# Reordering the FFN/SSM overlap across all engines, with a new PSUM bank assignment for batch 1

A Trainium2 kernel in raw Bass, reviewed for correctness before it was run.

## The reference

~~~python
import numpy as np
import jax
import jax.numpy as jnp
def _softmax(x, axis=-1):
    return jax.nn.softmax(x, axis=axis)
def _gelu(x):
    return jax.nn.gelu(x, approximate=True)
def _silu(x):
    return jax.nn.silu(x)
def _sigmoid(x):
    return jax.nn.sigmoid(x)
def _layernorm(x, axis=-1, eps=1e-05):
    m = jnp.mean(x, axis=axis, keepdims=True)
    v = jnp.var(x, axis=axis, keepdims=True)
    return (x - m) / jnp.sqrt(v + eps)
def _scatter_add(tgt, idx, src, axis=0):
    return tgt.at[idx].add(src)
def _segment_sum(src, seg, n):
    return jax.ops.segment_sum(src, seg, n)
kernel_name = 'mk_prb_d1_jaxref_r8_228753'
def setup_inputs(seed: int=0):
    np.random.seed(seed)
    _w = jnp.asarray
    def _L0_attn_setup():
        import jax, jax.numpy as jnp
        import numpy as np
        DIM = 256
        H = 32
        N = 128
        G = 1
        K = 4
        HID = 512
        P = HID // H
        CHUNK = 32
        EPS = 1e-06
        DT_MIN, DT_MAX = (0.001, 0.1)
        def _causal_conv_silu(xBC, w, bias):
            b, s, c = xBC.shape
            xp = jnp.pad(xBC, ((0, 0), (K - 1, 0), (0, 0)))
            y = sum((xp[:, k:k + s, :] * w[:, k] for k in range(K))) + bias
            return jax.nn.silu(y)
        def _chunked_scan(x, dt, A, B, C, D):
            b, s, h, p = x.shape
            n = B.shape[-1]
            nc, L = (s // CHUNK, CHUNK)
            xc = x.reshape(b, nc, L, h, p)
            dtc = dt.reshape(b, nc, L, h)
            Bc = B.reshape(b, nc, L, n)
            Cc = C.reshape(b, nc, L, n)
            dA = dtc * A
            dA_cs = jnp.cumsum(dA, axis=2)
            seg = dA_cs[:, :, :, None, :] - dA_cs[:, :, None, :, :]
            mask = jnp.tril(jnp.ones((L, L), bool))[None, None, :, :, None]
            decay = jnp.exp(jnp.where(mask, seg, -jnp.inf))
            CB = jnp.einsum('bcln,bcsn->bcls', Cc, Bc)
            y_intra = jnp.einsum('bcls,bclsh,bcsh,bcshp->bclhp', CB, decay, dtc, xc)
            decay_states = jnp.exp(dA_cs[:, :, -1:, :] - dA_cs)
            states = jnp.einsum('bclh,bclh,bclhp,bcln->bchpn', decay_states, dtc, xc, Bc)
            dA_chunk = dA_cs[:, :, -1, :]
            def step(prev, inp):
                st, dec = inp
                new = prev * jnp.exp(dec)[:, :, None, None] + st
                return (new, prev)
            init = jnp.zeros((b, h, p, n), x.dtype)
            _, prev_states = jax.lax.scan(step, init, (jnp.moveaxis(states, 1, 0), jnp.moveaxis(dA_chunk, 1, 0)))
            prev_states = jnp.moveaxis(prev_states, 0, 1)
            y_inter = jnp.einsum('bcln,bclh,bchpn->bclhp', Cc, jnp.exp(dA_cs), prev_states)
            y = (y_intra + y_inter).reshape(b, s, h, p)
            return y + x * D[None, None, :, None]
        key = jax.random.key(seed)
        ks = jax.random.split(key, 8)
        b, s = (2, 256)
        d_in = 2 * HID + 2 * G * N + H
        conv_dim = HID + 2 * G * N
        return {'x': jax.random.normal(ks[0], (b, s, DIM), jnp.float32), 'W_in': jax.random.normal(ks[1], (d_in, DIM), jnp.float32) / np.sqrt(DIM), 'conv_w': jax.random.normal(ks[2], (conv_dim, K), jnp.float32) / np.sqrt(K), 'conv_b': jnp.zeros((conv_dim,), jnp.float32), 'dt_bias': jnp.zeros((H,), jnp.float32), 'A_log': jnp.log(jax.random.uniform(ks[3], (H,), jnp.float32, 1.0, 16.0)), 'D': jnp.ones((H,), jnp.float32), 'norm_w': jnp.ones((HID,), jnp.float32), 'W_out': jax.random.normal(ks[4], (DIM, HID), jnp.float32) / np.sqrt(HID)}
    _L0_attn_in = _L0_attn_setup()
    def _L0_ffn_setup():
        import jax, jax.numpy as jnp
        import numpy as np
        B, S, H, I = (1, 64, 256, 768)
        def _quantized_matmul(x, w, scale):
            wq = w.astype(jnp.float8_e4m3fn).astype(x.dtype)
            y = jnp.einsum('bsi,io->bso', x, wq)
            return y * scale
        key = jax.random.key(seed)
        ks = jax.random.split(key, 7)
        return {'x': jax.random.normal(ks[0], (B, S, H), dtype=jnp.float32), 'gate_w': jax.random.normal(ks[1], (H, I), dtype=jnp.float32) * 0.02, 'up_w': jax.random.normal(ks[2], (H, I), dtype=jnp.float32) * 0.02, 'down_w': jax.random.normal(ks[3], (I, H), dtype=jnp.float32) * 0.02, 'gate_scale': jax.random.uniform(ks[4], (I,), dtype=jnp.float32, minval=0.5, maxval=1.5), 'up_scale': jax.random.uniform(ks[5], (I,), dtype=jnp.float32, minval=0.5, maxval=1.5), 'down_scale': jax.random.uniform(ks[6], (H,), dtype=jnp.float32, minval=0.5, maxval=1.5)}
    _L0_ffn_in = _L0_ffn_setup()
    _d = {'L0_attn_x': _L0_attn_in['x'], 'L0_attn_W_in': _L0_attn_in['W_in'], 'L0_attn_conv_w': _L0_attn_in['conv_w'], 'L0_attn_conv_b': _L0_attn_in['conv_b'], 'L0_attn_dt_bias': _L0_attn_in['dt_bias'], 'L0_attn_A_log': _L0_attn_in['A_log'], 'L0_attn_D': _L0_attn_in['D'], 'L0_attn_norm_w': _L0_attn_in['norm_w'], 'L0_attn_W_out': _L0_attn_in['W_out'], 'L0_ffn_gate_w': _L0_ffn_in['gate_w'], 'L0_ffn_up_w': _L0_ffn_in['up_w'], 'L0_ffn_down_w': _L0_ffn_in['down_w'], 'L0_ffn_gate_scale': _L0_ffn_in['gate_scale'], 'L0_ffn_up_scale': _L0_ffn_in['up_scale'], 'L0_ffn_down_scale': _L0_ffn_in['down_scale']}
    _x0 = _d['L0_attn_x']
    _d['L0_attn_x'] = jax.random.normal(jax.random.fold_in(jax.random.key(seed), 1), (2, 512, 256), dtype=_x0.dtype)
    del _x0
    return _d
def reference(L0_attn_x, L0_attn_W_in, L0_attn_conv_w, L0_attn_conv_b, L0_attn_dt_bias, L0_attn_A_log, L0_attn_D, L0_attn_norm_w, L0_attn_W_out, L0_ffn_gate_w, L0_ffn_up_w, L0_ffn_down_w, L0_ffn_gate_scale, L0_ffn_up_scale, L0_ffn_down_scale):
    def _L0_attn_ref(x, W_in, conv_w, conv_b, dt_bias, A_log, D, norm_w, W_out):
        import jax, jax.numpy as jnp
        import numpy as np
        DIM = 256
        H = 32
        N = 128
        G = 1
        K = 4
        HID = 512
        P = HID // H
        CHUNK = 32
        EPS = 1e-06
        DT_MIN, DT_MAX = (0.001, 0.1)
        def _causal_conv_silu(xBC, w, bias):
            b, s, c = xBC.shape
            xp = jnp.pad(xBC, ((0, 0), (K - 1, 0), (0, 0)))
            y = sum((xp[:, k:k + s, :] * w[:, k] for k in range(K))) + bias
            return jax.nn.silu(y)
        def _chunked_scan(x, dt, A, B, C, D):
            b, s, h, p = x.shape
            n = B.shape[-1]
            nc, L = (s // CHUNK, CHUNK)
            xc = x.reshape(b, nc, L, h, p)
            dtc = dt.reshape(b, nc, L, h)
            Bc = B.reshape(b, nc, L, n)
            Cc = C.reshape(b, nc, L, n)
            dA = dtc * A
            dA_cs = jnp.cumsum(dA, axis=2)
            seg = dA_cs[:, :, :, None, :] - dA_cs[:, :, None, :, :]
            mask = jnp.tril(jnp.ones((L, L), bool))[None, None, :, :, None]
            decay = jnp.exp(jnp.where(mask, seg, -jnp.inf))
            CB = jnp.einsum('bcln,bcsn->bcls', Cc, Bc)
            y_intra = jnp.einsum('bcls,bclsh,bcsh,bcshp->bclhp', CB, decay, dtc, xc)
            decay_states = jnp.exp(dA_cs[:, :, -1:, :] - dA_cs)
            states = jnp.einsum('bclh,bclh,bclhp,bcln->bchpn', decay_states, dtc, xc, Bc)
            dA_chunk = dA_cs[:, :, -1, :]
            def step(prev, inp):
                st, dec = inp
                new = prev * jnp.exp(dec)[:, :, None, None] + st
                return (new, prev)
            init = jnp.zeros((b, h, p, n), x.dtype)
            _, prev_states = jax.lax.scan(step, init, (jnp.moveaxis(states, 1, 0), jnp.moveaxis(dA_chunk, 1, 0)))
            prev_states = jnp.moveaxis(prev_states, 0, 1)
            y_inter = jnp.einsum('bcln,bclh,bchpn->bclhp', Cc, jnp.exp(dA_cs), prev_states)
            y = (y_intra + y_inter).reshape(b, s, h, p)
            return y + x * D[None, None, :, None]
        b, s, _ = x.shape
        zxbcdt = x @ W_in.T
        z, xBC, dt = jnp.split(zxbcdt, [HID, 2 * HID + 2 * G * N], axis=-1)
        xBC = _causal_conv_silu(xBC, conv_w, conv_b)
        xs, B, C = jnp.split(xBC, [HID, HID + G * N], axis=-1)
        A = -jnp.exp(A_log)
        dt = jnp.clip(jax.nn.softplus(dt + dt_bias), DT_MIN, DT_MAX)
        xs = xs.reshape(b, s, H, P)
        y = _chunked_scan(xs, dt, A, B, C, D).reshape(b, s, HID)
        y = y * jax.nn.silu(z)
        y = y * jax.lax.rsqrt(jnp.mean(y * y, axis=-1, keepdims=True) + EPS) * norm_w
        return y @ W_out.T
    def _L0_ffn_ref(x, gate_w, up_w, down_w, gate_scale, up_scale, down_scale):
        import jax, jax.numpy as jnp
        import numpy as np
        B, S, H, I = (1, 64, 256, 768)
        def _quantized_matmul(x, w, scale):
            wq = w.astype(jnp.float8_e4m3fn).astype(x.dtype)
            y = jnp.einsum('bsi,io->bso', x, wq)
            return y * scale
        gate = jax.nn.silu(_quantized_matmul(x, gate_w, gate_scale))
        up = _quantized_matmul(x, up_w, up_scale)
        fuse = gate * up
        return _quantized_matmul(fuse, down_w, down_scale)
    x = L0_attn_x
    xn = _layernorm(x, axis=-1)
    x = x + _L0_attn_ref(xn, L0_attn_W_in, L0_attn_conv_w, L0_attn_conv_b, L0_attn_dt_bias, L0_attn_A_log, L0_attn_D, L0_attn_norm_w, L0_attn_W_out) + _L0_ffn_ref(xn, L0_ffn_gate_w, L0_ffn_up_w, L0_ffn_down_w, L0_ffn_gate_scale, L0_ffn_up_scale, L0_ffn_down_scale)
    return x
_drawn_inputs = setup_inputs
def setup_inputs(seed=0):
    import zlib
    import numpy as np
    out = dict(_drawn_inputs(seed))
    spreads = {'L0_attn_conv_b': (0.0, 0.8),
     'L0_attn_dt_bias': (0.0, 2.0),
     'L0_attn_D': (1.0, 0.6),
     'L0_attn_norm_w': (1.0, 0.6)}
    factors = {'L0_ffn_gate_scale': 7.642,
     'L0_ffn_up_scale': 8.0,
     'L0_ffn_down_scale': 8.0,
     'L0_attn_A_log': 4.207}
    for name, (base, spread) in spreads.items():
        noise = np.random.default_rng([zlib.crc32(name.encode()), seed]).standard_normal(out[name].shape)
        drawn = base * np.exp(spread * noise) if base else spread * noise
        out[name] = jnp.asarray(drawn.astype(out[name].dtype))
    for name, factor in factors.items():
        out[name] = (out[name] * factor).astype(out[name].dtype)
    return out
~~~

## The kernel before

This version passed the check below.

Parts that the change does not touch are left out, as marked.

~~~python
from contextlib import ExitStack
import concourse.bass as bass
from concourse import mybir
ALU = mybir.AluOpType
ACT = mybir.ActivationFunctionType
F32 = mybir.dt.float32
F32R = mybir.dt.float32r
BF16 = mybir.dt.bfloat16
U32 = mybir.dt.uint32
P = 128
LC = 64
NS = 128
HP = 16
LN_EPS = 1e-5
RMS_EPS = 1e-6
DT_MIN, DT_MAX = 0.001, 0.1
EXPONENT = 0x7F800000
E4M3_MIN_NORMAL = 2.0 ** -6
ROUND_TO_E4M3 = 1.5 * 2.0 ** 20
CONV_ORDER = (4, 5, 0, 1, 2, 3)
FFN0 = range(0, 12)
FFN1 = range(12, 24)
BANKS = [
    [("xn_0", 0), ("w_c0", 0), ("conv_3", 0), ("xn_0", 1), ("dt", 1), ("dtok", 1), ("csT", 1)]
    + [("xtok", n) for n in range(8)],
    [("xn_1", 0), ("w_c1", 0), ("cs", 0), ("xn_1", 1), ("cs", 1)] + [("btcb", n) for n in range(8)],
    [("w_b0", 0), ("dt", 0), ("dtok", 0), ("csT", 0)] + [("gu", k) for k in FFN0 if k % 2]
    + [("s", c) for c in range(16) if c % 8 != 7],
    [("w_b1", 0), ("conv_4", 0), ("z_0", 0), ("conv_4", 1), ("conv_1", 1), ("z_0", 1), ("z_3", 1)]
    + [("inter", n) for n in range(8)],
    [("w_a0", 0), ("conv_5", 0), ("z_1", 0), ("conv_5", 1), ("conv_2", 1), ("z_1", 1)] + [("y", n) for n in range(8)],
    [("w_a1", 0), ("conv_0", 0), ("z_2", 0), ("conv_0", 1), ("conv_3", 1), ("z_2", 1)] + [("out", n) for n in range(8)],
    [("wo_0", 0), ("conv_1", 0), ("z_3", 0)] + [("gu", k) for k in FFN0 if k % 2 == 0] + [("gu", k) for k in FFN1],
    [("wo_1", 0), ("conv_2", 0)] + [("down", h) for h in range(4)],
]
def number_jobs():
    found = {}
    for k, users in enumerate(BANKS):
        before, fills = None, 0
        for job in users:
            fills += job[0] not in ("inter", "down")
            found[job] = k, before, fills
            before = job
    return found
def mamba_and_ffn_block(nc, x, w_in, conv_w, conv_b, dt_bias, a_log, d_skip, norm_w, w_out,
                        gate_w, up_w, down_w, gate_scale, up_scale, down_scale, out):
    NB, S, DIM = x.shape
    H = a_log.shape[0]
    HID = norm_w.shape[0]
    CONV = conv_w.shape[0]
    I = gate_w.shape[1]
    TAPS = conv_w.shape[1]
    NT = S // P
    NN = NB * NT
    NC = S // LC
    KT = DIM // P
    NM = HID // P
    NV = CONV // P
    NI = I // P
    NG = H // 2
    GM = NG // NM
    SH = S // 2
    NP = NI * 2 * NB
    JOB = number_jobs()
    with ExitStack() as ctx:
        def sb(name, shape, dt=F32):
            return ctx.enter_context(nc.sbuf_tensor(name, shape, dt))
        def sem(name):
            return ctx.enter_context(nc.semaphore(name))
        bank = [ctx.enter_context(nc.psum_tensor(f"bank{i}", [P, 512], F32)) for i in range(8)]
        cs_dram = nc.dram_tensor("cs_scratch", [NB, H, S], F32).ap()
# ... lines 72 to 213 left out
        def _(sp):
# ... lines 215 to 230 left out
            sp.dma_start(down_nat.rearrange("p (k i) -> p k i", i=DIM),
                         down_w.rearrange("(k p) i -> p k i", p=P)).then_inc(down_in, 16)
            with nc.allow_non_contiguous_dma(reason="small parameters"):
                for m in range(NM):
# ... lines 235 to 241 left out
            def store_cs(b):
                sp.wait_ge(csT_ready, b + 1)
                sp.dma_start(cs_dram[b], csT[:, :]).then_inc(cs_stored, 16)
            def spread_cs(n):
                b, t = divmod(n, NT)
# ... lines 247 to 252 left out
                elif n == 1:
                    wait_filled(sp, "wo_1")
                    sp.wait_ge(ffn_q_ready, 3)
                for j in range(2):
                    src = bass.AP(tensor=cs_dram.tensor, offset=(b * H + j) * S + t * P,
# ... lines 258 to 275 left out
        def _(pool):
# ... lines 277 to 287 left out
            pool.affine_select(out=suffix[:, :], in_=suffix[:, :], compare_op=ALU.is_ge, fill=0.0, base=-1,
                               pattern=[[-1, P]], channel_multiplier=1).then_inc(masks_step, 1)
            def reciprocal_std(b):
                pool.wait_ge(var_ready, b + 1)
                pool.wait_ge(half_ready, 1)
                pool.tensor_tensor(rstd[:, :], var_eps[:, :], minus_half[:, :], ALU.pow).then_inc(rstd_ready, 1)
            def round_weights(i, nat, q, arrived):
                pool.wait_ge(magic_ready, i + 1)
                pool.wait_ge(arrived, 16)
                pool.tensor_tensor(nat, nat, magic[i % 2], ALU.add).then_inc(added, 1)
                pool.wait_ge(added, i + 1)
                pool.tensor_tensor(q[:, :, :].rearrange("p k i -> p (k i)"), nat, magic[i % 2],
                                   ALU.subtract).then_inc(ffn_q_ready, 1)
            def segments(n):
                b, t = divmod(n, NT)
                pool.wait_ge(cs_spread[n % 3], 32 * (n // 3 + 1))
                pool.wait_ge(cs_s_ready, 4 * (b + 1))
                for part in range(2):
# ... lines 306 to 308 left out
                    pool.tensor_tensor(seg, at_s.unsqueeze(3).broadcast_to([P, NG // 2, 2, LC]), seg,
                                       ALU.subtract).then_inc(seg_ready, 1)
            def decayed_x(n):
                b, t = divmod(n, NT)
                pool.wait_ge(decays_ready, 3 * (b + 1))
                pool.wait_ge(xdt_ready, n + 1)
                if n >= 2:
                    wait_states_made(pool, n - 2)
                pool.tensor_tensor(xw[:, n % 2, :].rearrange("p (h q) -> p h q", q=HP),
                                   xdt[:, n % 2, :].rearrange("p (h q) -> p h q", q=HP),
                                   by_head(decay_out[:, b, t, :], [P, H, HP]), ALU.mult).then_inc(xw_ready, 1)
            def fuse_low(k):
                pool.wait_ge(hi_ready, k + 1)
                if k >= 2:
                    pool.wait_ge(down_done, k - 1)
                pool.tensor_tensor(fuse_lo[:, k % 2, :], fuse[:, k % 2, :], fuse_hi[:, k % 2, :].bitcast(F32),
                                   ALU.subtract).then_inc(lo_ready, 1)
            def add_ffn(n):
                pool.wait_ge(ffn_out, n + 1)
                pool.tensor_tensor(x_sb[:, n, :], x_sb[:, n, :], ffn[:, n % 2, :], ALU.add).then_inc(ffn_added, 1)
            def sum_squares(n):
                pool.wait_ge(square_ready, n + 1)
                pool.tensor_tensor(sq2[:, :, :], square[:, 0:2, :], square[:, 2:4, :], ALU.add).then_inc(sq2_ready, 1)
                pool.wait_ge(sq2_ready, n + 1)
                if n:
                    wait_filled(pool, "out", n - 1)
                pool.tensor_tensor(sqsum[:, :], sq2[:, 0, :], sq2[:, 1, :], ALU.add).then_inc(sqsum_ready, 1)
            def reciprocal_rms(n):
                pool.wait_ge(ms_ready, n + 1)
                pool.tensor_tensor(rrms[:, n % 2:n % 2 + 1], ms[:, n % 2:n % 2 + 1], minus_half[:, 0:1],
                                   ALU.pow).then_inc(rrms_ready, 1)
            reciprocal_std(0)
            round_weights(0, gate_nat, gate_q, gate_in)
            round_weights(1, up_nat, up_q, up_in)
            pool.wait_ge(ffn_q_ready, 2)
            pool.memset(xdiag[:, :, :, :], 0.0).then_inc(zeros_ready, 1)
            pool.memset(btok[:, :, :, :], 0.0).then_inc(zeros_ready, 1)
            reciprocal_std(1)
            round_weights(2, down_nat, down_q, down_in)
            for j in range(NP // 2):
                fuse_low(j)
                if j == NI + 1:
                    add_ffn(0)
                    add_ffn(1)
            add_ffn(2)
            add_ffn(3)
            segments(0)
            decayed_x(0)
            for n in range(NN + 1):
                k = NP // 2 + 2 * n
                if k < NP:
                    if n:
                        fuse_low(k - 1)
                elif k == NP:
                    fuse_low(k - 1)
                if n + 1 < NN:
                    segments(n + 1)
                if n:
                    sum_squares(n - 1)
                if k < NP:
                    fuse_low(k)
                if n + 1 < NN:
                    decayed_x(n + 1)
                if n:
                    reciprocal_rms(n - 1)
                if n == 3:
                    add_ffn(4)
                    add_ffn(5)
                if n == 6:
                    add_ffn(6)
                    add_ffn(7)
        @block.tensor
        def _(pe):
            def claim(name, n=0):
                k, before, _ = JOB[name, n]
                if before:
                    pe.wait_ge(*read_out(*before))
                return bank[k]
            def fill(name, n=0):
                return full[JOB[name, n][0]]
            def turn(dst, src, n):
# ... lines 390 to 399 left out
            def turn_w_out():
                pe.wait_ge(w_out_in, 16)
                for n in range(2):
# ... lines 403 to 408 left out
                    last.then_inc(fill(f"wo_{n}"), 1)
            def turn_xn(b):
                for k in range(KT):
                    to = claim(f"xn_{k}", b)
# ... lines 413 to 424 left out
            def sums_of_da(b):
# ... lines 426 to 428 left out
                for t in range(NT):
                    for n, part in enumerate(parts):
                        last = pe.matmul(to[0:H, t * P:(t + 1) * P], part[:, t, :], tri[:, :],
                                         start=(n == 0), stop=(n == 2))
                last.then_inc(fill("csT", b), 1)
                to = claim("cs", b)
                for t in range(NT):
# ... lines 436 to 441 left out
                for c in range(NC):
                    for n, part in enumerate(parts):
                        last = pe.matmul(to[:, 2 * P + c * H:2 * P + (c + 1) * H], whole[:, c % 2, :],
                                         part[:, c // 2, :], start=(n == 0), stop=(n == 2))
                last.then_inc(fill("cs", b), 1)
            def turn_dt(b):
                to = claim("dtok", b)
                pe.wait_ge(da_ready, b + 1)
                for t in range(NT):
                    last = pe.transpose(to[:, t * 2 * H:(t + 1) * 2 * H], dtA[2 * H:4 * H, t * P:(t + 1) * P],
                                        ident[2 * H:4 * H, 2 * H:4 * H])
                last.then_inc(fill("dtok", b), 1)
            def gate_up(k):
                h, i = divmod(k, NI)
                b, half = divmod(h, 2)
                if k == 0:
                    pe.wait_ge(ffn_q_ready, 2)
                to = claim("gu", k)
                for at, q in ((0, gate_q), (SH, up_q)):
                    for n, (part, kt) in enumerate([(part, kt) for kt in range(KT) for part in (xn_hi, xn_lo)]):
                        last = pe.matmul(to[:, at:at + SH], q[:, kt, i * P:(i + 1) * P],
                                         part[:, b, kt, half * SH:(half + 1) * SH],
                                         start=(n == 0), stop=(n == 2 * KT - 1))
                last.then_inc(fill("gu", k), 1)
            def down(k):
                h, i = divmod(k, NI)
                to = claim("down", h) if i == 0 else bank_of("down", h)
                if k == 0:
                    pe.wait_ge(ffn_q_ready, 3)
                pe.wait_ge(lo_ready, k + 1)
                for t in range(2):
# ... lines 473 to 476 left out
                last.then_inc(down_done, 1)
            def turn_tokens(n):
                b, t = divmod(n, NT)
                cols = slice(t * P, (t + 1) * P)
                to = claim("xtok", n)
                for m in range(NM):
                    last = turn(to[:, m * P:(m + 1) * P], xbc[:, b, m, cols], P)
                last.then_inc(fill("xtok", n), 1)
                to = claim("btcb", n)
                turn(to[:, 0:P], xbc[:, b, 4, cols], P)
                pe.matmul(to[:, P:2 * P], xbc[:, b, 4, cols], xbc[:, b, 5, cols],
                          start=True, stop=True).then_inc(fill("btcb", n), 1)
            def chunk_state(c):
                n, e = divmod(c, 2)
# ... lines 491 to 506 left out
            def within_chunks(n):
                b, t = divmod(n, NT)
                to = claim("y", n)
                if n == 0:
                    pe.wait_ge(diag_ready, NM)
                for m in range(NM):
                    pe.matmul(to[:, m * P:(m + 1) * P], diag_d[:, m, :], xbc[:, b, m, t * P:(t + 1) * P],
# ... lines 514 to 526 left out
                pe.wait_ge(inter_ready, n + 1)
                for m in range(NM):
                    last = pe.matmul(to[:, m * P:(m + 1) * P], inter[:, n % 2, m * P:(m + 1) * P], ident[:, :],
                                     start=False, stop=True, skip_group_check=True)
                last.then_inc(fill("y", n), 1)
            def out_projection(n):
                b, t = divmod(n, NT)
                to = claim("out", n)
                if n == 0:
                    pe.wait_ge(wo_ready, NM)
                pe.wait_ge(y_ready, n + 1)
                for m in range(NM):
                    pe.matmul(to[:, 0:DIM], sz[:, b, m, t * P:(t + 1) * P], woT[:, m, :], start=(m == 0),
                              stop=(m == NM - 1), skip_group_check=True)
            def sum_of_squares(n):
                pe.wait_ge(sqsum_ready, n + 1)
                pe.matmul(bank_of("out", n)[:, DIM:DIM + 1], sqsum[:, :], ones[:, :], start=False, stop=True,
                          skip_group_check=True).then_inc(fill("out", n), 1)
            def convolved(n, b):
                i = CONV_ORDER[n]
                in_projection(f"conv_{i}", b, HID + i * P)
            def dt_projection(b):
                in_projection("dt", b, 2 * HID + 2 * NS + H - P)
            pe.wait_ge(ident_ready, 1)
            turn_w_in("w_b", w_b_in, 32, (8, 9, 10))
            turn_xn(0)
            turn_w_in("w_a", w_a_in, 16, range(4, 8))
            pe.wait_ge(w_lo_ready, 2)
            pe.wait_ge(xn_lo_ready, KT)
            dt_projection(0)
            convolved(0, 0)
            convolved(1, 0)
            turn_w_out()
            pe.wait_ge(w_lo_ready, 4)
            convolved(2, 0)
            turn_dt(0)
            convolved(3, 0)
            turn_w_in("w_c", w_c_in, 16, range(0, 4))
            convolved(4, 0)
            convolved(5, 0)
            pe.wait_ge(w_lo_ready, 6)
            for i in range(NM):
                in_projection(f"z_{i}", 0, i * P)
            sums_of_da(0)
            turn_xn(1)
            gate_up(0)
            pe.wait_ge(xn_lo_ready, 2 * KT)
            dt_projection(1)
            for j in range(NP // 2):
                if j < NV:
                    convolved(j, 1)
                elif j < NV + NM:
                    in_projection(f"z_{j - NV}", 1, (j - NV) * P)
                if j == 2:
                    turn_dt(1)
                if j == 4:
                    sums_of_da(1)
                if j + 1 < NP // 2:
                    gate_up(j + 1)
                down(j)
            pe.wait_ge(silu_done, NV)
            turn_tokens(0)
            for n in range(NN):
                k = NP // 2 + 2 * n
                chunk_state(2 * n)
                if n + 1 < NN:
                    if n + 1 == NT:
                        pe.wait_ge(silu_done, 2 * NV)
                    turn_tokens(n + 1)
                if k < NP:
                    gate_up(k)
                if n:
                    out_projection(n - 1)
                if n and k <= NP:
                    down(k - 1)
                if n % NT < NT - 1:
                    chunk_state(2 * n + 1)
                if k < NP:
                    gate_up(k + 1)
                if n:
                    sum_of_squares(n - 1)
                if k < NP:
                    down(k)
                from_states(n)
                within_chunks(n)
            out_projection(NN - 1)
            sum_of_squares(NN - 1)
        @block.scalar
        def _(act):
            with nc.allow_non_contiguous_dma(reason="small parameters"):
                act.dma_start(heads[3 * H:4 * H, 0:1],
                              dt_bias.rearrange("(h o) -> h o", o=1)).then_inc(front_params_in, 16)
                act.dma_start(heads[3 * H:4 * H, 1:2],
                              a_log.rearrange("(h o) -> h o", o=1)).then_inc(front_params_in, 16)
                act.dma_start(convw[:, :, :], conv_w.rearrange("(m p) k -> p m k", p=P)).then_inc(front_params_in, 16)
                act.dma_start(convb[:, :], conv_b.rearrange("(m p) -> p m", p=P)).then_inc(front_params_in, 16)
                act.dma_start(normw[:, :], norm_w.rearrange("(m p) -> p m", p=P)).then_inc(norm_w_in, 16)
            def weights_high(name, col, width):
                for k in range(KT):
                    src = wait_filled(act, f"{name}{k}")
                    act.activation(w_hi[:, k, col:col + width], src[:, 0:width], ACT.Copy).then_inc(w_hi_ready, 1)
            def xn_high(b):
                for k in range(KT):
                    src = wait_filled(act, f"xn_{k}", b)
                    act.activation(xn_hi[:, b, k, :], src[:, :], ACT.Copy).then_inc(xn_hi_ready, 1)
            def softplus(b):
                src = wait_filled(act, "dt", b)
                if b:
                    wait_filled(act, "dtok", b - 1)
                act.activation(dtA[3 * H:4 * H, :], src[3 * H:4 * H, :], ACT.Exp,
                               bias=heads[3 * H:4 * H, 0:1]).then_inc(dt_exp, 1)
# ... lines 638 to 650 left out
            def diagonals():
                act.wait_ge(d_skip_in, 16 * NM)
                for m in range(NM):
                    act.activation(diag_d[:, m, :], ident[:, :], ACT.Copy, scale=dcol[:, m:m + 1]).then_inc(diag_ready, 1)
            def decays(b):
                src = wait_filled(act, "csT", b)
                if b:
                    act.wait_ge(cs_stored, 16 * b)
                act.activation(csT[:, :], src[0:H, :], ACT.Copy).then_inc(csT_ready, 1)
                src = wait_filled(act, "cs", b)
                act.activation(decay_in[:, b, :, :], src[:, 0:P].rearrange("p (t h) -> p t h", h=H),
                               ACT.Exp).then_inc(decays_ready, 1)
                act.activation(decay_out[:, b, :, :], src[:, P:2 * P].rearrange("p (t h) -> p t h", h=H),
                               ACT.Exp).then_inc(decays_ready, 1)
                act.activation(decay_all[:, b, :, :], src[:, 2 * P:4 * P].rearrange("p (c h) -> p c h", h=H),
                               ACT.Exp).then_inc(decays_ready, 1)
            def silu_conv(n, b):
                i = CONV_ORDER[n]
                act.wait_ge(conv_done, b * NV + n + 1)
                act.activation(xbc[:, b, i, :], xbc[:, b, i, :], ACT.Silu).then_inc(silu_done, 1)
            def silu_z(i, b):
                src = wait_filled(act, f"z_{i}", b)
                act.activation(sz[:, b, i, :], src[:, :], ACT.Silu).then_inc(sz_ready, 1)
            def gate(k):
                i = k % NI
                src = wait_filled(act, "gu", k)
                if k >= 2:
                    act.wait_ge(lo_ready, k - 1)
                act.activation(fuse[:, k % 2, :], src[:, 0:SH], ACT.Silu,
                               scale=gscale[:, i:i + 1]).then_inc(gate_ready, 1)
            def fuse_high(k):
                act.wait_ge(fuse_ready, k + 1)
                if k >= 2:
                    act.wait_ge(down_done, k - 1)
                act.activation(fuse_hi[:, k % 2, :], fuse[:, k % 2, :], ACT.Copy).then_inc(hi_ready, 1)
            def b_tokens(n):
                src = wait_filled(act, "btcb", n)
                act.wait_ge(zeros_ready, 2)
                if n >= 2:
                    wait_states_made(act, n - 2)
                for e in range(2):
                    rows = slice(e * LC, (e + 1) * LC)
                    act.activation(btok[rows, n % 2, e, :], src[rows, 0:P], ACT.Copy).then_inc(btok_ready, 1)
            def spread_x(n):
                act.wait_ge(xdt_ready, n + 1)
                act.wait_ge(zeros_ready, 2)
# ... lines 697 to 704 left out
            def exp_segments(n):
                for part in range(2):
                    seg = mix[:, n % 3, part * NG // 2:(part + 1) * NG // 2, :]
                    act.wait_ge(seg_ready, 2 * n + part + 1)
                    act.activation(seg, seg, ACT.Relu).then_inc(seg_capped, 1)
                    act.wait_ge(seg_capped, 2 * n + part + 1)
                    act.activation(seg, seg, ACT.Exp, scale=-1.0).then_inc(seg_exp, 1)
            def squares(n):
                b, t = divmod(n, NT)
                act.wait_ge(y_ready, n + 1)
                if n:
                    act.wait_ge(sq2_ready, n)
                act.activation(square[:, :, :], sz[:, b, :, t * P:(t + 1) * P], ACT.Square).then_inc(square_ready, 1)
            weights_high("w_b", HID + 512, 2 * P + H)
            xn_high(0)
            act.wait_ge(front_params_in, 4 * 16)
            act.activation(heads[3 * H:4 * H, 2:3], heads[3 * H:4 * H, 1:2], ACT.Exp).then_inc(a_exp, 1)
            weights_high("w_a", HID, 512)
            softplus(0)
            last_tap(0, 0)
            last_tap(1, 0)
            w_out_normed()
            last_tap(2, 0)
            last_tap(3, 0)
            weights_high("w_c", 0, 512)
            last_tap(4, 0)
            last_tap(5, 0)
            for n in range(NM):
                silu_conv(n, 0)
            for i in range(NM):
                silu_z(i, 0)
            for n in range(NM, NV):
                silu_conv(n, 0)
            decays(0)
            xn_high(1)
            diagonals()
            softplus(1)
            act.wait_ge(scales_in, 3 * 16)
            gate(0)
            act.wait_ge(ffn_q_ready, 3)
            for j in range(NP // 2):
                fuse_high(j)
                if j < NV:
                    last_tap(j, 1)
                elif j < NV + NM:
                    silu_conv(j - NV, 1)
                    silu_z(j - NV, 1)
                if j == NV - 1:
                    decays(1)
                if j + 1 < NP // 2:
                    gate(j + 1)
            for n in range(NM, NV):
                silu_conv(n, 1)
            b_tokens(0)
            spread_x(0)
            exp_segments(0)
            for n in range(NN):
                k = NP // 2 + 2 * n
                if k < NP:
                    gate(k)
                if n + 1 < NN:
                    b_tokens(n + 1)
                if k < NP:
                    fuse_high(k)
                if n:
                    squares(n - 1)
                if k < NP:
                    gate(k + 1)
                if n + 1 < NN:
                    spread_x(n + 1)
                if k < NP:
                    fuse_high(k + 1)
                if n + 1 < NN:
                    exp_segments(n + 1)
            squares(NN - 1)
        @block.vector
        def _(dve):
            def masks():
                dve.wait_ge(masks_step, 5)
                dve.memset(whole[0:LC, 0, :], 1.0).then_inc(masks_ready, 1)
                dve.memset(whole[LC:P, 1, :], 1.0).then_inc(masks_ready, 1)
                dve.memset(tri[0:LC, LC:P], 0.0).then_inc(masks_ready, 1)
                dve.memset(suffix[LC:P, 0:LC], 0.0).then_inc(masks_ready, 1)
                for e in range(2):
                    dve.tensor_copy(causal[e * LC:(e + 1) * LC, :],
                                    tri[e * LC:(e + 1) * LC, e * LC:(e + 1) * LC]).then_inc(masks_ready, 1)
                dve.memset(ones[:, :], 1.0).then_inc(masks_ready, 1)
            def layer_norm_stats(b):
                for t in range(NT):
                    if t % 2 == 0:
# ... lines 795 to 803 left out
            def layer_norm(b):
                dve.wait_ge(rstd_ready, b + 1)
                if b:
                    wait_filled(dve, "xn_1", b - 1)
                for t in range(NT):
                    dve.tensor_scalar(xn[:, t, :], x_sb[:, b * NT + t, :], meanvar[:, t, 0:1], rstd[:, t:t + 1],
# ... lines 810 to 817 left out
            def magic_numbers(i, nat, arrived):
                dve.wait_ge(arrived, 16)
                if i >= 2:
                    dve.wait_ge(ffn_q_ready, i - 1)
                dve.tensor_scalar(magic[i % 2].bitcast(U32), nat.bitcast(U32), EXPONENT, None,
                                  ALU.bitwise_and).then_inc(expo_step, 1)
                dve.wait_ge(expo_step, i + 1)
                dve.tensor_scalar(magic[i % 2], magic[i % 2], E4M3_MIN_NORMAL, ROUND_TO_E4M3, ALU.max,
                                  ALU.mult).then_inc(magic_ready, 1)
            def xn_low(b):
                for k in range(KT):
                    src = wait_filled(dve, f"xn_{k}", b)
# ... lines 830 to 832 left out
            def time_steps(b):
                dve.wait_ge(dt_ln, b + 1)
                dt = dtA[3 * H:4 * H, :]
                dve.tensor_scalar(dt, dt, DT_MIN, DT_MAX, ALU.max, ALU.min).then_inc(dt_clipped, 1)
                dve.wait_ge(dt_clipped, b + 1)
                dve.tensor_scalar(dtA[2 * H:3 * H, :], dt, heads[3 * H:4 * H, 3:4], None,
                                  ALU.mult).then_inc(da_ready, 1)
            def other_taps(n, b):
                i = CONV_ORDER[n]
                src = bank_of(f"conv_{i}", b)
                dve.wait_ge(tap_done, b * NV + n + 1)
                for k in range(1, TAPS):
                    if k > 1:
                        dve.wait_ge(tap_step, (b * NV + n) * (TAPS - 2) + k - 1)
                    done = tap_step if k < TAPS - 1 else conv_done
                    dve.scalar_tensor_tensor(out=xbc[:, b, i, k:S], in0=src[:, 0:S - k],
                                             scalar=convw[:, i, TAPS - 1 - k:TAPS - k], in1=xbc[:, b, i, k:S],
                                             op0=ALU.mult, op1=ALU.add).then_inc(done, 1)
            def split_da(b):
                src = wait_filled(dve, "dtok", b)[:, 0:NT * 2 * H].rearrange("p (t h) -> p t h", h=2 * H)
                if b:
                    wait_filled(dve, "cs", b - 1)
                da = src[:, :, 0:H]
                dve.tensor_copy(dtok[:, b, :, :], src[:, :, H:2 * H]).then_inc(dtok_ready, 1)
                dve.tensor_copy(da_hi[:, :, :], da).then_inc(dtok_step, 1)
                dve.wait_ge(dtok_step, 3 * b + 1)
# ... lines 859 to 862 left out
                dve.tensor_tensor(da_lo[:, :, :], rest1[:, :, :], da_mid[:, :, :], ALU.subtract).then_inc(da_split, 1)
            def chunk_sums(b):
                src = bank_of("cs", b)
                dve.wait_ge(decays_ready, 3 * (b + 1))
                for j in range(2):
                    for e in range(2):
                        rows = slice(e * LC, (e + 1) * LC)
                        pick = lambda ap: ap.rearrange("p t (g j) -> p t g j", j=2)[:, :, :, j]
                        dve.tensor_copy(
                            cs_s[j * LC:(j + 1) * LC, b, :, e:NC:2].rearrange("p g t -> p t g"),
                            pick(src[rows, 0:P].rearrange("p (t h) -> p t h", t=NT))).then_inc(cs_s_ready, 1)
            def x_times_dt(n):
                b, t = divmod(n, NT)
                src = wait_filled(dve, "xtok", n)
                dve.wait_ge(dtok_ready, b + 1)
                if n >= 2:
                    dve.wait_ge(xdiag_ready, 4 * n - 4)
                    dve.wait_ge(xw_ready, n - 1)
                dve.tensor_tensor(xdt[:, n % 2, :].rearrange("p (h q) -> p h q", q=HP),
                                  src[:, :].rearrange("p (h q) -> p h q", q=HP),
                                  by_head(dtok[:, b, t, :], [P, H, HP]), ALU.mult).then_inc(xdt_ready, 1)
            def masked_cb(n):
                dve.wait_ge(masks_ready, 7)
                dve.wait_ge(btok_ready, 2 * n + 2)
# ... lines 887 to 910 left out
            def scale_inter(n):
# ... lines 912 to 921 left out
                dve.tensor_tensor(inter[rows, n % 2, :].rearrange("p (h q) -> p h q", q=HP),
                                  src[rows, :].rearrange("p (h q) -> p h q", q=HP),
                                  by_head(decay_in[rows, b, t, :], [count, H, HP]), ALU.mult).then_inc(inter_ready, 1)
            def fuse_up(k):
                src = bank_of("gu", k)
                dve.wait_ge(gate_ready, k + 1)
# ... lines 928 to 937 left out
            def gated(n):
                b, t = divmod(n, NT)
                cols = slice(t * P, (t + 1) * P)
                src = wait_filled(dve, "y", n)
                dve.wait_ge(sz_ready, NM * (b + 1))
                dve.tensor_tensor(sz[:, b, :, cols], src[:, :].rearrange("p (m l) -> p m l", m=NM), sz[:, b, :, cols],
                                  ALU.mult).then_inc(y_ready, 1)
            def ffn_result(h):
# ... lines 946 to 950 left out
                    dve.tensor_tensor(ffn[:, n % 2, :], src[:, t * DIM:(t + 1) * DIM], dscale[:, :],
                                      ALU.mult).then_inc(ffn_out, 1)
            def wait_filled_down(h):
                dve.wait_ge(down_done, NI * (h + 1))
                return bank_of("down", h)
            def mean_square(n):
                src = wait_filled(dve, "out", n)
                if n >= 2:
                    dve.wait_ge(rrms_ready, n - 1)
                dve.tensor_scalar(ms[:, n % 2:n % 2 + 1], src[:, DIM:DIM + 1], 1.0 / HID, RMS_EPS, ALU.mult,
                                  ALU.add).then_inc(ms_ready, 1)
            def result(n):
                dve.wait_ge(rrms_ready, n + 1)
                dve.wait_ge(ffn_added, n + 1)
                src = bank_of("out", n)
                dve.scalar_tensor_tensor(out=x_sb[:, n, :], in0=src[:, 0:DIM], scalar=rrms[:, n % 2:n % 2 + 1],
                                         in1=x_sb[:, n, :], op0=ALU.mult, op1=ALU.add).then_inc(res_ready, 1)
            layer_norm_stats(0)
            layer_norm(0)
            masks()
            weights_low("w_b", 0, HID + 512, 2 * P + H)
            xn_low(0)
            dve.wait_ge(a_exp, 1)
            dve.tensor_scalar(heads[3 * H:4 * H, 3:4], heads[3 * H:4 * H, 2:3], -1.0, None,
                              ALU.mult).then_inc(a_neg, 1)
            weights_low("w_a", 2, HID, 512)
            magic_numbers(0, gate_nat, gate_in)
            dve.wait_ge(a_neg, 1)
            time_steps(0)
            other_taps(0, 0)
            magic_numbers(1, up_nat, up_in)
            other_taps(1, 0)
            weights_low("w_c", 4, 0, 512)
            other_taps(2, 0)
            magic_numbers(2, down_nat, down_in)
            layer_norm_stats(1)
            other_taps(3, 0)
            split_da(0)
            layer_norm(1)
            other_taps(4, 0)
            other_taps(5, 0)
            chunk_sums(0)
            xn_low(1)
            dve.wait_ge(scales_in, 3 * 16)
            fuse_up(0)
            time_steps(1)
            for j in range(NP // 2):
                if j < NV:
                    other_taps(j, 1)
                if j == 2:
                    split_da(1)
                if j == NV:
                    chunk_sums(1)
                    ffn_result(0)
                if j + 1 < NP // 2:
                    fuse_up(j + 1)
            ffn_result(1)
            x_times_dt(0)
            masked_cb(0)
            mix_tile(0, 0)
            for n in range(NN):
                k = NP // 2 + 2 * n
                if n:
                    gated(n - 1)
                mix_tile(n, 1)
                next_state(2 * n)
                if k < NP:
                    fuse_up(k)
                if n + 1 < NN:
                    x_times_dt(n + 1)
                    masked_cb(n + 1)
                if n % NT < NT - 1:
                    next_state(2 * n + 1)
                if n == 3:
                    ffn_result(2)
                if n == 6:
                    ffn_result(3)
                if k < NP:
                    fuse_up(k + 1)
                scale_inter(n)
                if n:
                    mean_square(n - 1)
                    result(n - 1)
                if n + 1 < NN:
                    mix_tile(n + 1, 0)
            gated(NN - 1)
            mean_square(NN - 1)
            result(NN - 1)
_INS = ['L0_attn_x', 'L0_attn_W_in', 'L0_attn_conv_w', 'L0_attn_conv_b', 'L0_attn_dt_bias', 'L0_attn_A_log',
        'L0_attn_D', 'L0_attn_norm_w', 'L0_attn_W_out', 'L0_ffn_gate_w', 'L0_ffn_up_w', 'L0_ffn_down_w',
        'L0_ffn_gate_scale', 'L0_ffn_up_scale', 'L0_ffn_down_scale']
def kernel(**inputs):
# ... lines 1043 to 1048 left out
    for name in _INS:
        a = _np.ascontiguousarray(inputs[name])
        arrays[f"in_{name}"] = a
        args.append(nc.dram_tensor(f"in_{name}", a.shape, _mybir.dt.from_np(a.dtype), kind="ExternalInput").ap())
    shape = inputs['L0_attn_x'].shape
    args.append(nc.dram_tensor("out_0", shape, _mybir.dt.float32, kind="ExternalOutput").ap())
# ... lines 1055 to 1058 left out
~~~

## The change

The change tightens the middle section, where the FFN tiles of batch 0 are interleaved with the projections and convolutions of batch 1. Each engine now issues the next gate/up tile before the convolution work of the same trip. The second layer norm and its transposes move earlier, and the first scan tile (`turn_tokens(0)`, `x_times_dt(0)`, `decayed_x(0)`, `segments(0)`) moves into the FFN loop. The batch-1 cumulative sums move to the end of that loop. `BANKS` is rewritten so that each moved PSUM job finds a bank that is free at its new time.

~~~diff
--- before.py
+++ after.py
@@ -20,17 +20,18 @@
 CONV_ORDER = (4, 5, 0, 1, 2, 3)
 FFN0 = range(0, 12)
 FFN1 = range(12, 24)
 BANKS = [
-    [("xn_0", 0), ("w_c0", 0), ("conv_3", 0), ("xn_0", 1), ("dt", 1), ("dtok", 1), ("csT", 1)]
-    + [("xtok", n) for n in range(8)],
-    [("xn_1", 0), ("w_c1", 0), ("cs", 0), ("xn_1", 1), ("cs", 1)] + [("btcb", n) for n in range(8)],
-    [("w_b0", 0), ("dt", 0), ("dtok", 0), ("csT", 0)] + [("gu", k) for k in FFN0 if k % 2]
+    [("xn_0", 0), ("w_c0", 0), ("conv_3", 0), ("cs", 0), ("dtok", 1)] + [("xtok", n) for n in range(8)],
+    [("xn_1", 0), ("w_c1", 0), ("xn_1", 1), ("dt", 1)] + [("btcb", n) for n in range(8)],
+    [("w_b0", 0), ("dt", 0), ("dtok", 0), ("xn_0", 1), ("csT", 0)] + [("gu", k) for k in FFN0 if k % 2]
     + [("s", c) for c in range(16) if c % 8 != 7],
     [("w_b1", 0), ("conv_4", 0), ("z_0", 0), ("conv_4", 1), ("conv_1", 1), ("z_0", 1), ("z_3", 1)]
     + [("inter", n) for n in range(8)],
-    [("w_a0", 0), ("conv_5", 0), ("z_1", 0), ("conv_5", 1), ("conv_2", 1), ("z_1", 1)] + [("y", n) for n in range(8)],
-    [("w_a1", 0), ("conv_0", 0), ("z_2", 0), ("conv_0", 1), ("conv_3", 1), ("z_2", 1)] + [("out", n) for n in range(8)],
+    [("w_a0", 0), ("conv_5", 0), ("z_1", 0), ("conv_5", 1), ("conv_2", 1), ("z_1", 1), ("cs", 1)]
+    + [("y", n) for n in range(8)],
+    [("w_a1", 0), ("conv_0", 0), ("z_2", 0), ("conv_0", 1), ("conv_3", 1), ("z_2", 1), ("csT", 1)]
+    + [("out", n) for n in range(8)],
     [("wo_0", 0), ("conv_1", 0), ("z_3", 0)] + [("gu", k) for k in FFN0 if k % 2 == 0] + [("gu", k) for k in FFN1],
     [("wo_1", 0), ("conv_2", 0)] + [("down", h) for h in range(4)],
 ]
 def number_jobs():
@@ -339,22 +340,22 @@
                                    ALU.pow).then_inc(rrms_ready, 1)
             reciprocal_std(0)
             round_weights(0, gate_nat, gate_q, gate_in)
             round_weights(1, up_nat, up_q, up_in)
-            pool.wait_ge(ffn_q_ready, 2)
+            reciprocal_std(1)
+            round_weights(2, down_nat, down_q, down_in)
             pool.memset(xdiag[:, :, :, :], 0.0).then_inc(zeros_ready, 1)
             pool.memset(btok[:, :, :, :], 0.0).then_inc(zeros_ready, 1)
-            reciprocal_std(1)
-            round_weights(2, down_nat, down_q, down_in)
             for j in range(NP // 2):
                 fuse_low(j)
                 if j == NI + 1:
                     add_ffn(0)
                     add_ffn(1)
+                if j == NI + 2:
+                    decayed_x(0)
+                    segments(0)
             add_ffn(2)
             add_ffn(3)
-            segments(0)
-            decayed_x(0)
             for n in range(NN + 1):
                 k = NP // 2 + 2 * n
                 if k < NP:
                     if n:
@@ -566,27 +567,28 @@
             convolved(5, 0)
             pe.wait_ge(w_lo_ready, 6)
             for i in range(NM):
                 in_projection(f"z_{i}", 0, i * P)
+            turn_xn(1)
             sums_of_da(0)
-            turn_xn(1)
             gate_up(0)
             pe.wait_ge(xn_lo_ready, 2 * KT)
             dt_projection(1)
             for j in range(NP // 2):
+                if j + 1 < NP // 2:
+                    gate_up(j + 1)
                 if j < NV:
                     convolved(j, 1)
                 elif j < NV + NM:
                     in_projection(f"z_{j - NV}", 1, (j - NV) * P)
+                down(j)
                 if j == 2:
                     turn_dt(1)
-                if j == 4:
+                if j == NV:
+                    pe.wait_ge(silu_done, NV)
+                    turn_tokens(0)
+                if j == NV + NM:
                     sums_of_da(1)
-                if j + 1 < NP // 2:
-                    gate_up(j + 1)
-                down(j)
-            pe.wait_ge(silu_done, NV)
-            turn_tokens(0)
             for n in range(NN):
                 k = NP // 2 + 2 * n
                 chunk_state(2 * n)
                 if n + 1 < NN:
@@ -734,30 +736,31 @@
             for i in range(NM):
                 silu_z(i, 0)
             for n in range(NM, NV):
                 silu_conv(n, 0)
+            xn_high(1)
             decays(0)
-            xn_high(1)
+            softplus(1)
             diagonals()
-            softplus(1)
             act.wait_ge(scales_in, 3 * 16)
             gate(0)
+            fuse_high(0)
             act.wait_ge(ffn_q_ready, 3)
             for j in range(NP // 2):
-                fuse_high(j)
+                if j + 1 < NP // 2:
+                    gate(j + 1)
                 if j < NV:
                     last_tap(j, 1)
                 elif j < NV + NM:
+                    silu_z(j - NV, 1)
+                if j + 1 < NP // 2:
+                    fuse_high(j + 1)
+                if j >= NV:
                     silu_conv(j - NV, 1)
-                    silu_z(j - NV, 1)
-                if j == NV - 1:
-                    decays(1)
-                if j + 1 < NP // 2:
-                    gate(j + 1)
-            for n in range(NM, NV):
-                silu_conv(n, 1)
-            b_tokens(0)
-            spread_x(0)
+                if j == NV + 1:
+                    b_tokens(0)
+                    spread_x(0)
+            decays(1)
             exp_segments(0)
             for n in range(NN):
                 k = NP // 2 + 2 * n
                 if k < NP:
@@ -980,34 +983,35 @@
             other_taps(0, 0)
             magic_numbers(1, up_nat, up_in)
             other_taps(1, 0)
             weights_low("w_c", 4, 0, 512)
+            layer_norm_stats(1)
             other_taps(2, 0)
             magic_numbers(2, down_nat, down_in)
-            layer_norm_stats(1)
             other_taps(3, 0)
             split_da(0)
             layer_norm(1)
             other_taps(4, 0)
             other_taps(5, 0)
+            xn_low(1)
             chunk_sums(0)
-            xn_low(1)
             dve.wait_ge(scales_in, 3 * 16)
             fuse_up(0)
             time_steps(1)
             for j in range(NP // 2):
+                if j + 1 < NP // 2:
+                    fuse_up(j + 1)
                 if j < NV:
                     other_taps(j, 1)
-                if j == 2:
+                if j == 3:
                     split_da(1)
                 if j == NV:
-                    chunk_sums(1)
                     ffn_result(0)
-                if j + 1 < NP // 2:
-                    fuse_up(j + 1)
+                if j == NV + 1:
+                    x_times_dt(0)
+                    masked_cb(0)
+            chunk_sums(1)
             ffn_result(1)
-            x_times_dt(0)
-            masked_cb(0)
             mix_tile(0, 0)
             for n in range(NN):
                 k = NP // 2 + 2 * n
                 if n:
~~~

## The check

The check is the build for the chip, then a run in the instruction-level simulator with its race detector on. The run must end, and the outputs must be finite and agree with the reference within bounds. The ways it can end:

A. it passes
B. a data race: two accesses to the same memory (SBUF, PSUM or DRAM) that nothing orders, a PSUM bank conflict among them
C. a semaphore race: a wait that different increments can meet, or an increment or clear that is not ordered with a wait and can change what the wait sees
D. deadlock or hang: instructions wait on each other for ever, whether the build finds the cycle, the simulator stops, or the run times out
E. NaN or inf turns up in an output or on the way
F. wrong values: finite, but they differ from the reference by more than the check allows
G. a read of memory that was never written or still holds another tile's data, or an access out of bounds
H. the build refuses the kernel: no space, an operand or instruction that the hardware rules do not allow, or a check of the builder such as low-precision accumulation
I. the chip stops the program with an error

## The review, before the run

The sizes are NT=4, NN=8, KT=2, NM=4, NV=6, NI=6 and NP=24, so the middle loop runs j=0..11. The arithmetic is unchanged. The risk lies in ordering.

**Fill order per bank.** `full[k]` is counted in `BANKS` order, so PE must fill each bank in that order.
- Bank 0: xn_0, w_c0, conv_3, cs(0), dtok(1) at j=2, xtok(0) at j=6. This matches.
- Bank 1: xn_1, w_c1, xn_1(1), dt(1), btcb(0). This matches.
- Bank 2: dtok(0), xn_0(1), csT(0), gu 1. It needs `turn_xn(1)` before `sums_of_da(0)`, which is the new order.
- Banks 4 and 5: z_1 at j=7 and z_2 at j=8, then csT(1) and cs(1) at j=10, then y and out. These match.
- Banks 3, 6 and 7 are unchanged and still agree.

**Start of the middle section.** csT(0) needs xn_0(1) read out. ACT now runs `xn_high(1)` before `decays(0)`, and DVE runs `xn_low(1)` before `chunk_sums(0)`. Either engine left in its old order would have deadlocked; both were moved. ACT's early `fuse_high(0)` needs `fuse_up(0)`, which waits on `gate(0)` and `decays(0)`, both earlier on ACT.

**FFN loop.** `gate(j+1)` waits lo_ready ≥ j, which is `fuse_low(j-1)`. `fuse_high(j+1)` waits fuse_ready ≥ j+2 and down_done ≥ j, which is `down(j-1)`. PE issues `gate_up(j+1)` before `down(j)`, so every dependency points to an earlier trip or an earlier place in the same trip. The double buffers of `fuse`, `fuse_hi` and `fuse_lo` keep their guards.
- At j=6, `down(6)` claims down(1) and needs ffn_out ≥ 2. DVE gives this after `fuse_up(7)`, whose `gate_up(7)` precedes `down(6)` on PE.
- At j=7, DVE `masked_cb(0)` waits btok_ready ≥ 2. ACT reaches `b_tokens(0)` after `fuse_high(8)`, which needs only `fuse_up(8)` (already issued) and `down(6)`. `spread_x(0)` needs `x_times_dt(0)`, which comes before `masked_cb(0)`.
- At j=8, Pool `decayed_x(0)` has decays_ready ≥ 3 and xdt_ready ≥ 1.

**Delayed `decays(1)`.** It follows the ACT loop and needs csT(1) and cs(1) from PE j=10. `chunk_sums(1)` follows the DVE loop and waits decays_ready ≥ 6. `claim("y", 0)` now waits on cs(1) and `claim("out", 0)` on csT(1). No engine needs batch-1 decays earlier.

**Counts.** Twelve gates, fuse_highs, fuse_ups and fuse_lows are issued before the main loop, as before. `silu_conv(0..5, 1)` runs at j=6..11 and `silu_z(0..3, 1)` at j=6..9, each in its own old order. silu_done, sz_ready and conv_done keep their meaning.

**PSUM collisions.** cs(1) is read by ACT and then by DVE through decays_ready. csT(1) and dt(1) are read by ACT alone. The other shared banks keep their ACT-then-DVE chains. The column written by `sum_of_squares` relies on the `start` in `out_projection` clearing the bank, so csT(1) as the bank's previous user does no harm.

**Removed wait.** `pool.wait_ge(ffn_q_ready, 2)` before the memsets suggests that `xdiag` or `btok` shares bytes with the `up_nat` or `magic[1]` views. Round 2 now lies between and waits added ≥ 3. That add follows round 1's subtract on the same in-order queue, so the read has finished. Sharing with `down_nat` or `magic[0]` would already have raced in the old version.

**ACT wait.** `fuse_high(0)` now precedes `act.wait_ge(ffn_q_ready, 3)`. That wait most likely guards `last_tap(·, 1)` writing `xbc[:, 1]`, whose 3072 columns equal the two 1536-column views `gate_nat` and `up_nat`. It still precedes those writes.

**Least trusted place.** `segments(0)` at j=8 needs cs_spread[0] ≥ 32 from SP, whose call order is not shown. If `store_cs(1)` came before `spread_cs(0)`, SP would wait for `decays(1)`, which needs later fuse_lows, and the kernel would hang. The separate n==1 clause in `spread_cs` suggests that tile 0 is spread early, straight after `store_cs(0)`.

Chances: A 78%, B 8%, C 1%, D 8%, E 1%, F 2%, G 1%, H 1%, I 0%.

Forecast: A

## The result

The version passed the check.

## Which parts matter

Each of these was run through the same check:

- the change without its part at lines 24 to 32 (from `[("xn_0", 0), ("w_c0", 0), ("conv_3", 0), ("xn_0", 1), ("dt", 1), ("dt`) of the kernel before: deadlocked ("DeadlockException: Deadlock detected! / simulate(): machine quiescent with 13 timeline(s) still parked — deadlock: /   core 0 I-164: parked on SemWait { wait: SyncWait { sync_type: semaphore, id: 181, ant_name: Some("hi_ready"), wait_mode: sem_ge_imm, wait_value: Some(1), wait_reg: None }, receive_overhead_ns: 35 }")
- the change without its part at lines 343 to 356 (from `pool.wait_ge(ffn_q_ready, 2)`) of the kernel before: passed the check
- the change without its part at lines 580 to 746 (from `if j == 2:`) of the kernel before: deadlocked ("DeadlockException: Deadlock detected! / simulate(): machine quiescent with 19 timeline(s) still parked — deadlock: /   core 0 I-164: parked on SemWait { wait: SyncWait { sync_type: semaphore, id: 181, ant_name: Some("hi_ready"), wait_mode: sem_ge_imm, wait_value: Some(1), wait_reg: None }, receive_overhead_ns: 35 }")

## Why

The version passes because the bank table and the program orders of PE, ACT and DVE were changed to agree with each other. `claim` waits for the previous user of a bank in `BANKS` to be read out, and `wait_filled` counts fills in that same list order. The table is therefore a second statement of PE's program order.

**The start of batch 1.** On PE, `turn_xn(1)` now stands before `sums_of_da(0)`. The new bank 2 list has `("dtok", 0), ("xn_0", 1), ("csT", 0)`, so the claim of csT(0) waits for xn_0(1) to be read out. On ACT, `xn_high(1)` now stands before `decays(0)`, so that read can happen. On DVE, `xn_low(1)` stands before `chunk_sums(0)`.

**The run with the old bank table.** It deadlocked.
- In the old bank 1 list, `("cs", 0)` comes before `("xn_1", 1)`.
- PE reaches `claim("xn_1", 1)` inside `turn_xn(1)` first. It waits for cs(0) to be read out, but PE fills cs(0) only in `sums_of_da(0)`, later in its own code.
- ACT stops in `xn_high(1)`, ahead of `gate(0)` and `fuse_high(0)`. Pool's `fuse_low(0)` then has no first `hi_ready`.
- This fits the reported wait for `hi_ready` at 1. That wait is a consequence, not the place of the fault.

**The run without lines 580 to 746.** It also deadlocked, on the same wait. Counted from the hunk headers, the part runs from `if j == 2:` on PE to `fuse_high(j)` on ACT.
- ACT has `decays(0)` before `xn_high(1)` again, while PE's earlier `turn_xn(1)` and the new table stay.
- PE, in `sums_of_da(0)`, waits for xn_0(1) to be read by `xn_high(1)`.
- ACT stands earlier, in `decays(0)`, waiting for PE to fill csT(0). Neither can move.
- The part also restores PE's old loop tail and, by its line range, takes away ACT's new `gate(j + 1)` without bringing the old one back, so the run does not isolate the ACT swap. Those changes take effect after `gate(0)` and `gate_up(0)`, and the first `fuse_high(0)` does not need them, so they do not explain an unmet first `hi_ready`. By the printed code the swap alone closes the cycle, provided that `read_out` of xn_0(1), in the lines left out, waits for ACT's read directly or through `xn_low(1)`.

**The run without the Pool part.** It passed. The early `reciprocal_std(1)`, the early round 2 and the early `decayed_x(0)` and `segments(0)` are therefore not needed for correctness. Both Pool orders work with the other engines' new order. The run does not test dropping `pool.wait_ge(ffn_q_ready, 2)` from the old Pool order, which is not run.

**The FFN loop.** In each trip PE issues `gate_up(j + 1)` before `down(j)`, and ACT issues `gate(j + 1)` before `fuse_high(j + 1)`. `gate(j + 1)` needs `lo_ready` at j, which is `fuse_low(j - 1)`. `fuse_high(j + 1)` needs `down_done` at j, which is `down(j - 1)`. Both stand at the same or an earlier trip, so the two-slot buffers stay guarded without a cycle.

**The first scan tile.** `turn_tokens(0)` is issued at j = 6. `x_times_dt(0)` and `b_tokens(0)` are at j = 7, with `x_times_dt(0)` ahead of `masked_cb(0)` on DVE and `b_tokens(0)` ahead of `spread_x(0)` on ACT. Swapping the DVE pair would put the wait of `masked_cb(0)` for `b_tokens(0)` ahead of `x_times_dt(0)`. ACT does reach `b_tokens(0)` before `spread_x(0)`, so by the printed code the swap alone closes no cycle (not run).

**Batch 1 sums.** At j = 10 PE fills csT(1) and cs(1), which now stand after z_2(1) and z_1(1). `decays(1)` and `chunk_sums(1)` follow the loops on ACT and DVE.

The evidence does not settle why the memsets once waited for `ffn_q_ready`, nor SP's call order. The pass shows only that neither fails in the simulator.

## On a chip

Nothing shown ran on a chip, and no run shows whether the new order is faster. The Trainium skill's page "PSUM — Partial Sum Buffer" says that two engines meeting in one bank and 32-partition quadrant raise an error, and that `has_written` bits persist from earlier kernels. The remapped banks therefore rest on every `claim`, every wait between two readers of a bank and every `start=` flag being right on hardware too.

## The review in hindsight

The forecast was right. The deciding step was the pairing under "Start of the middle section": "csT(0) needs xn_0(1) read out. ACT now runs `xn_high(1)` before `decays(0)`". Together with the bank-by-bank check of PE's fill order, it names the coupling that both deadlocked runs expose.

The sentence "Either engine left in its old order would have deadlocked" is partly borne out. The run that restores ACT's order deadlocked, though it alters PE's loop tail and ACT's loop as well. The DVE half is not run, and it depends on what `read_out` waits for, which is in the lines left out.

The account of the removed Pool wait, that `xdiag` or `btok` shares bytes with `up_nat` or `magic[1]`, remains a guess that no run tests. The place trusted least, `segments(0)` behind SP's spreads, held. The run with the old Pool order shows that both positions of that call work.

## What to carry to other kernels

Where a table lists the successive users of each bank, treat it as a copy of the filler's program order. After any reordering, walk each list against the filling engine and against every reading engine. Restoring the old table alone turned this passing change into a deadlock, and so did restoring the part that holds ACT's old order. The parked wait in the tool message may be far downstream, so work back to the first claim whose predecessor is filled later on the filling engine, or is read behind a wait for a fill that comes after that claim.
